# A change to a kernel

A Trainium2 kernel in raw Bass. Each change is traced through the code before it is run; then its result is given, and at the end why.

## The inputs

The reference program's inputs, by name, type and shape:

~~~text
x: float32 [32, 128, 256]
ctx_1024: float32 [32, 128, 256]
mask_BxS2_bf1: bool [32, 128]
L0_xattn_ln1_g: float32 [256]
L0_xattn_ln1_b: float32 [256]
L0_xattn_ln2_g: float32 [256]
L0_xattn_ln2_b: float32 [256]
L0_xattn_ln3_g: float32 [256]
L0_xattn_ln3_b: float32 [256]
L0_xattn_a1_wq: float32 [256, 256]
L0_xattn_a1_wk: float32 [256, 256]
L0_xattn_a1_wv: float32 [256, 256]
L0_xattn_a1_wo: float32 [256, 256]
L0_xattn_a1_bo: float32 [256]
L0_xattn_a2_wq: float32 [256, 256]
L0_xattn_a2_wk: float32 [256, 256]
L0_xattn_a2_wv: float32 [256, 256]
L0_xattn_a2_wo: float32 [256, 256]
L0_xattn_a2_bo: float32 [256]
L0_xattn_ff_w1: float32 [256, 2048]
L0_xattn_ff_b1: float32 [2048]
L0_xattn_ff_w2: float32 [1024, 256]
L0_xattn_ff_b2: float32 [256]
L0_xattn_d_q1: float32 [1]
L0_xattn_d_k1: float32 [1]
L0_xattn_d_v1: float32 [1]
L0_xattn_d_w1: float32 [1]
L0_xattn_d_q2: float32 [1]
L0_xattn_d_k2: float32 [1]
L0_xattn_d_v2: float32 [1]
L0_xattn_d_w2: float32 [1]
L1_xattn_Wq: float32 [256, 1024]
L1_xattn_Wk: float32 [256, 1024]
L1_xattn_Wv: float32 [256, 1024]
L1_xattn_Wo: float32 [1024, 256]
L1_xattn_ln_gamma: float32 [256]
L1_xattn_ln_beta: float32 [256]
~~~

## The kernel

This version passes the check below. Parts that the changes do not touch are left out, as marked.

~~~python
from contextlib import ExitStack
import concourse.bass as bass
from concourse import mybir
ALU = mybir.AluOpType
ACT = mybir.ActivationFunctionType
F32 = mybir.dt.float32
BF16 = mybir.dt.bfloat16
U8 = mybir.dt.uint8
AX = mybir.AxisListType
P = 128
B = 32
D = 256
KD = D // P
H = 16
DH = D // H
HW = 64
# ... lines 17 to 19 left out
BANK = 512
# ... lines 21 to 24 left out
CONST = dict(ident=0, cos=128, sin=192, cosq=256, sinq=320, even=384, odd=385, magic=386, mhalf=387, low=388, high=389,
# ... lines 26 to 28 left out
def wait_from(eng, sem, count):
    if not isinstance(count, int) or count > 0:
        eng.wait_ge(sem, count)
def live(b, n=B):
    return not isinstance(b, int) or 0 <= b < n
def upto(count, most):
    return min(count, most) if isinstance(count, int) else count
# ... lines 36 to 45 left out
def quantised_attention(nc, sh, name, wq, wk, wv, wo, gcol, bcol, dcol, bias, ctx_dram, first_inputs, weights_in):
# ... lines 47 to 51 left out
    with stack:
        xs, ident, cst, col, row = sh.xs, sh.ident, sh.cst, sh.col, sh.row
        magic = cst[:, CONST["magic"]:CONST["magic"] + 1]
        stats = [sb(f"stats{i}", [P, 6]) for i in range(2)]
        mv = [sb(f"mv{i}", [P, 2]) for i in range(2)]
        rstd = [sb(f"rstd{i}", [P, 2]) for i in range(2)]
        xn = [sb(f"xn{i}", [P, D]) for i in range(2)]
        hT = [sb(f"hT{i}", [P, KD, P]) for i in range(2)]
        cT = [sb(f"cT{i}", [P, KD, P]) for i in range(2)] if ctx_dram is not None else None
        qkvm = [sb(f"qkvm{i}", [P, 3 * D]) for i in range(2)]
        low = sb("low", [P, 3 * D], BF16)
        qT = [sb(f"qT{i}", [P, KD, P], BF16) for i in range(2)]
        kT = [sb(f"kT{i}", [P, KD, 2, P], BF16) for i in range(2)]
# ... lines 65 to 70 left out
        rows = [sb(f"rows{i}", [P, 4, H]) for i in range(2)]
        o = [sb(f"o{i}", [P, D]) for i in range(2)]
        oT = [sb(f"oT{i}", [P, KD, P]) for i in range(2)]
        sc = sb("sc", [P, 8])
        bank_ln, bank_qk, bank_v, bank_o = sh.bank[0], sh.bank[1], sh.bank[2], sh.bank[7]
# ... lines 76 to 78 left out
        stats_ready = sem("stats_ready")
        rstd_ready = sem("rstd_ready")
        xn_ready = sem("xn_ready")
        xnT_done = sem("xnT_done")
        hT_ready = sem("hT_ready")
        ctx_in = [sem(f"ctx_in{i}") for i in range(2)]
        qk_done = sem("qk_done")
        v_done = sem("v_done")
        qkm_ready = sem("qkm_ready")
        vm_ready = sem("vm_ready")
        clip_ready = sem("clip_ready")
# ... lines 90 to 93 left out
        exp_ready = sem("exp_ready")
        row_ready = sem("row_ready")
        y_ready = sem("y_ready")
        yT_done = sem("yT_done")
        ym_ready = sem("ym_ready")
        pT_ready = sem("pT_ready")
        av_done = sem("av_done")
        o_ready = sem("o_ready")
        oT_done = sem("oT_done")
        oT_ready = sem("oT_ready")
        proj_done = sem("proj_done")
        biased = sem("biased")
# ... lines 106 to 112 stand in the diff
            if ctx_dram is None:
                return
            def step(t, r):
                b = t + 1
                if live(b):
                    wait_from(sp, v_done, b - 1)
                    sp.dma_start(cT[(r + 1) % 2][:, :, :].rearrange("p k t -> p (k t)"),
                                 ctx_dram[bass.ds(b * P, P), :]).then_inc(ctx_in[(r + 1) % 2], 16)
            pipeline(sp, step, FIRST, LAST, LOOP, UNROLL, ROUNDS)
        @block.vector
        def _(dve):
            dve.wait_ge(sh.consts_in, sh.CONSTS)
            d = col[:, dcol:dcol + 4]
            dve.reciprocal(sc[:, 0:3], d[:, 0:3]).then_inc(steps_ready, 1)
            dve.tensor_tensor(sc[:, 3:4], d[:, 0:1], d[:, 1:2], ALU.mult).then_inc(steps_ready, 1)
            dve.tensor_tensor(sc[:, 4:5], d[:, 2:3], d[:, 3:4], ALU.mult).then_inc(steps_ready, 1)
            dve.wait_ge(steps_ready, 3)
            dve.tensor_scalar(sc[:, 3:4], sc[:, 3:4], DH ** -0.5, None, ALU.mult).then_inc(steps_ready, 1)
            def step(t, r):
                b = t + 1
                if live(b):
                    p = (r + 1) % 2
                    dve.wait_ge(rstd_ready, 2 * b + 2)
# ... lines 136 to 155 stand in the diff
                        dve.wait_ge(scores_done, 4 * b + g + 1)
                        dve.tensor_reduce(mx[p][:, 4 * g:4 * g + 4],
                                          bank_s[g % 2][:, :].rearrange("q (h k) -> q h k", h=4),
                                          AX.X, ALU.max).then_inc(max_ready, 1)
                def subtract(g):
                    b, p = t - 1, (r - 1) % 2
                    if live(b):
                        dve.wait_ge(max_ready, 4 * b + g + 1)
                        if g == 0:
                            wait_from(dve, y_ready, 2 * (b - 1))
                        dve.tensor_tensor(e[p][:, 4 * g:4 * g + 4, :],
                                          bank_s[g % 2][:, :].rearrange("q (h k) -> q h k", h=4),
                                          mx[p][:, 4 * g:4 * g + 4, None].to_broadcast([P, 4, P]),
                                          ALU.subtract).then_inc(sub_ready, 1)
                def clip_probs(g):
                    b, p = t - 3, (r - 3) % 2
                    if live(b):
                        dve.wait_ge(ym_ready, 4 * b + g + 1)
                        if g == 0:
                            wait_from(dve, av_done, b - 1)
# ... lines 176 to 186 stand in the diff
                row_max(3)
                subtract(2)
                clip_probs(3)
                subtract(3)
                b = t
                if live(b):
                    p = r % 2
                    dve.wait_ge(qkm_ready, 2 * b + 2)
                    dve.wait_ge(vm_ready, b + 1)
                    wait_from(dve, ints_ready, 4 * b)
                    dve.tensor_scalar(low[:, :], qkvm[p][:, :], MAGIC, 127.0, ALU.subtract,
                                      ALU.min).then_inc(clip_ready, 1)
                    dve.wait_ge(clip_ready, b + 1)
                    wait_from(dve, scores_done, 4 * (b - 1))
                    dve.tensor_scalar(qT[p][:, :, :].rearrange("c m t -> c (m t)"), low[:, 0:D], -128.0, None,
                                      ALU.max).then_inc(ints_ready, 1)
                    for n, parity in enumerate(("even", "odd")):
                        c = CONST[parity]
                        dve.tensor_scalar(kT[p][:, :, n, :], low[:, D:2 * D].rearrange("c (m t) -> c m t", m=KD),
                                          -128.0, cst[:, c:c + 1], ALU.max, ALU.mult).then_inc(ints_ready, 1)
# ... lines 207 to 230 stand in the diff
            pool.wait_ge(sh.consts_in, sh.CONSTS)
            def step(t, r):
                b = t - 2
                if live(b):
                    p = r % 2
                    pool.wait_ge(row_ready, 4 * b + 4)
                    wait_from(pool, yT_done, 4 * (b - 1))
                    for n in range(2):
                        hs = slice(8 * n, 8 * n + 8)
                        pool.tensor_tensor(y[p][:, hs, :], e[p][:, hs, :],
                                           rows[p][:, 3, hs, None].to_broadcast([P, 8, P]),
                                           ALU.mult).then_inc(y_ready, 1)
                b = t + 2
                if live(b):
                    p = r % 2
                    pool.wait_ge(stats_ready, 2 * b + 2)
                    wait_from(pool, xn_ready, b - 1)
                    pool.tensor_tensor(rstd[p][:, 0:1], mv[p][:, 1:2],
                                       cst[:, CONST["eps0"]:CONST["eps0"] + 1], ALU.add).then_inc(rstd_ready, 1)
                    pool.wait_ge(rstd_ready, 2 * b + 1)
                    pool.tensor_tensor(rstd[p][:, 1:2], rstd[p][:, 0:1],
                                       cst[:, CONST["mhalf"]:CONST["mhalf"] + 1], ALU.pow).then_inc(rstd_ready, 1)
                b = t + 1
                if live(b):
                    pool.wait_ge(xn_ready, b + 1)
                    pool.tensor_tensor(x_of(b), x_of(b), row[:, bias, :], ALU.add).then_inc(biased, 1)
            pipeline(pool, step, FIRST, LAST, LOOP, UNROLL, ROUNDS)
        @block.scalar
# ... lines 259 to 281 stand in the diff
                        act.wait_ge(yT_done, 4 * b + g + 1)
                        wait_from(act, pT_ready, 4 * (b - 1) + g + 1)
                        act.activation(ym[:, g, :], bank_t[g % 2][:, :], ACT.Identity,
                                       bias=magic, scale=1.0).then_inc(ym_ready, 1)
                def exponentials(n):
                    b, p = t - 1, (r - 1) % 2
                    if live(b):
                        act.wait_ge(sub_ready, 4 * b + 2 * n + 2)
                        es = e[p][:, 8 * n:8 * n + 8, :].rearrange("q h k -> q (h k)")
                        act.activation(es, es, ACT.Exp, scale=sc[:, 3:4]).then_inc(exp_ready, 1)
                def turned_output():
                    b, p = t - 4, r % 2
                    if live(b):
                        act.wait_ge(oT_done, b + 1)
                        wait_from(act, proj_done, b - 1)
                        act.activation(oT[p][:, :, :].rearrange("c k t -> c (k t)"), bank_o[:, D:2 * D],
                                       ACT.Copy).then_inc(oT_ready, 1)
                def turned_norm():
                    b, p = t + 1, (r + 1) % 2
                    if live(b):
                        act.wait_ge(xnT_done, b + 1)
                        wait_from(act, v_done, b - 1)
                        for n in range(KD):
                            act.activation(hT[p][:, n, :], bank_ln[:, n * P:(n + 1) * P], ACT.Identity,
# ... lines 306 to 318 stand in the diff
            for s, n in weights_in:
# ... lines 320 to 328 stand in the diff
                    for s in range(H):
                        h = s % 4 // 2 * 8 + s // 4 * 2 + s % 2
# ... lines 331 to 356 stand in the diff
                        if g == 0:
                            pe.wait_ge(ints_ready, 4 * b + 3)
                        wait_from(pe, sub_ready, 4 * b + g - 1)
                        q = slice(32 * g, 32 * g + 32)
                        for m in range(KD):
                            mm = pe.matmul(bank_s[g % 2][:, m * 2 * P:(m + 1) * 2 * P], qT[p][q, m, :],
                                           kT[p][q, m, :, :].rearrange("c n k -> c (n k)"), start=True, stop=True)
                        mm.then_inc(scores_done, 1)
                def transpose_probs(g):
                    b, p = t - 3, (r - 3) % 2
                    if live(b):
                        pe.wait_ge(y_ready, 2 * b + g // 2 + 1)
                        wait_from(pe, ym_ready, 4 * b + g - 1)
                        for n in range(4):
                            mm = pe.transpose(bank_t[g % 2][:, n * P:(n + 1) * P], y[p][:, 4 * g + n, :], ident)
                        mm.then_inc(yT_done, 1)
                def turn_output():
                    b, p = t - 4, r % 2
                    if live(b):
                        pe.wait_ge(o_ready, b + 1)
                        for n in range(KD):
# ... lines 378 to 390 stand in the diff
                    b, p = t + 1, (r + 1) % 2
# ... lines 392 to 411 stand in the diff
def gated_feed_forward(nc, sh, w1, w2, weights_in):
    stack = ExitStack()
    def sb(n, shape, dt=F32):
        return stack.enter_context(nc.sbuf_tensor(f"ff_{n}", shape, dt))
    def sem(n):
        return stack.enter_context(nc.semaphore(f"ff_{n}"))
    with stack:
        xs, ident, cst, col, row = sh.xs, sh.ident, sh.cst, sh.col, sh.row
        PAIRS, T2 = B // 2, 2 * P
        M = FF // P
        gcol, bcol, b1 = COLS["ln3_g"], COLS["ln3_b"], COLS["ff_b1"]
        stats = [sb(f"stats{i}", [P, 2, 6]) for i in range(2)]
        mv = [sb(f"mv{i}", [P, 2, 2]) for i in range(2)]
        rstd = [sb(f"rstd{i}", [P, 2, 2]) for i in range(2)]
        xn = [sb(f"xn{i}", [P, 2, D]) for i in range(2)]
        hT = [sb(f"hT{i}", [P, KD, T2]) for i in range(2)]
        gl = [sb(f"gl{i}", [P, T2]) for i in range(4)]
        gated = [sb(f"gated{i}", [P, M, T2]) for i in range(2)]
        bank_ln, bank_h, bank_y = sh.bank[0], sh.bank[1:5], sh.bank[5:7]
        stats_ready = sem("stats_ready")
        rstd_ready = sem("rstd_ready")
        xn_ready = sem("xn_ready")
        xnT_done = sem("xnT_done")
        hT_ready = sem("hT_ready")
# ... lines 436 to 439 left out
        biased = sem("biased")
        resid_done = sem("resid_done")
        def x_of(b):
            return xs[:, bass.ds(b * (2 * D), 2 * D)]
        FIRST, LAST, LOOP, UNROLL, ROUNDS = -2, PAIRS + 1, 3, 2, 5
        block = stack.enter_context(nc.Block())
        @block.vector
        def _(dve):
            def step(t, r):
                b = t + 1
                if live(b, PAIRS):
                    p = (r + 1) % 2
                    dve.wait_ge(rstd_ready, 2 * b + 2)
                    wait_from(dve, xnT_done, b - 1)
                    for u in range(2):
                        dve.tensor_scalar(xn[p][:, u, :], xs[:, bass.ds(b * (2 * D) + u * D, D)], mv[p][:, u, 0:1],
                                          rstd[p][:, u, 1:2], ALU.subtract, ALU.mult).then_inc(xn_ready, 1)
                b = t
                if live(b, PAIRS):
                    p = r % 2
                    wait_from(dve, down_done, b - 1)
                    for m in range(M):
                        dve.wait_ge(gelu_ready, M * b + m + 1)
                        dve.scalar_tensor_tensor(gated[p][:, m, :], bank_h[m % 4][:, T2:2 * T2],
                                                 col[:, b1 + m:b1 + m + 1], gl[m % 4][:, :], ALU.add,
                                                 ALU.mult).then_inc(gated_ready, 1)
                b = t + 2
                if live(b, PAIRS):
                    p = r % 2
                    for u in range(2):
                        dve.bn_stats(stats[p][:, u, :], xs[:, bass.ds(b * (2 * D) + u * D, D)]).then_inc(stats_ready, 1)
                    wait_from(dve, rstd_ready, 2 * (b - 1))
                    wait_from(dve, xn_ready, 2 * (b - 1))
                    dve.wait_ge(stats_ready, 4 * b + 2)
                b = t - 1
                if live(b, PAIRS):
                    dve.wait_ge(down_done, b + 1)
                    dve.wait_ge(biased, b + 1)
                    dve.tensor_tensor(x_of(b), bank_y[(r - 1) % 2][:, :], x_of(b), ALU.add).then_inc(resid_done, 1)
                b = t + 2
                if live(b, PAIRS):
                    for u in range(2):
                        dve.bn_aggr(mv[p][:, u, :], stats[p][:, u, :]).then_inc(stats_ready, 1)
            pipeline(dve, step, FIRST, LAST, LOOP, UNROLL, ROUNDS)
        @block.gpsimd
        def _(pool):
            def step(t, r):
                b = t + 2
                if live(b, PAIRS):
                    p = r % 2
                    pool.wait_ge(stats_ready, 4 * b + 4)
                    wait_from(pool, xn_ready, 2 * (b - 1))
                    pool.tensor_tensor(rstd[p][:, :, 0], mv[p][:, :, 1],
                                       cst[:, CONST["eps0"]:CONST["eps0"] + 1].to_broadcast([P, 2]),
                                       ALU.add).then_inc(rstd_ready, 1)
                    pool.wait_ge(rstd_ready, 2 * b + 1)
                    pool.tensor_tensor(rstd[p][:, :, 1], rstd[p][:, :, 0],
                                       cst[:, CONST["mhalf"]:CONST["mhalf"] + 1].to_broadcast([P, 2]),
                                       ALU.pow).then_inc(rstd_ready, 1)
                b = t + 1
                if live(b, PAIRS):
                    pool.wait_ge(xn_ready, 2 * b + 2)
                    x2 = x_of(b).rearrange("p (u d) -> p u d", u=2)
                    pool.tensor_tensor(x2, x2, row[:, None, ROWS["ff_b2"], :].to_broadcast([P, 2, D]),
                                       ALU.add).then_inc(biased, 1)
            pipeline(pool, step, FIRST, LAST, LOOP, UNROLL, ROUNDS)
        @block.scalar
        def _(act):
            def step(t, r):
                b = t
                if live(b, PAIRS):
                    for m in range(M):
                        act.wait_ge(up_done, M * b + m + 1)
                        wait_from(act, gated_ready, M * b + m - 3)
                        act.activation(gl[m % 4][:, :], bank_h[m % 4][:, 0:T2], ACT.Gelu,
                                       bias=col[:, b1 + M + m:b1 + M + m + 1], scale=1.0).then_inc(gelu_ready, 1)
                b = t + 1
                if live(b, PAIRS):
# ... lines 518 to 520 left out
                    for k in range(KD):
                        act.activation(hT[p][:, k, :], bank_ln[:, k * T2:(k + 1) * T2], ACT.Identity,
                                       bias=col[:, bcol + k:bcol + k + 1],
                                       scale=col[:, gcol + k:gcol + k + 1]).then_inc(hT_ready, 1)
            pipeline(act, step, FIRST, LAST, LOOP, UNROLL, ROUNDS)
        @block.tensor
        def _(pe):
            for s, n in weights_in:
                pe.wait_ge(s, n)
            def step(t, r):
                b = t
                if live(b, PAIRS):
                    p = r % 2
                    pe.wait_ge(hT_ready, 2 * b + 2)
                    for m in range(M):
                        wait_from(pe, gated_ready, M * b + m - 3)
                        for n, c in enumerate((FF + m * P, m * P)):
                            for k in range(KD):
                                mm = pe.matmul(bank_h[m % 4][:, n * T2:(n + 1) * T2], w1[:, k, c:c + P],
                                               hT[p][:, k, :], start=(k == 0), stop=(k == KD - 1))
                        mm.then_inc(up_done, 1)
                b = t + 1
                if live(b, PAIRS):
                    p = (r + 1) % 2
                    pe.wait_ge(xn_ready, 2 * b + 2)
                    wait_from(pe, hT_ready, 2 * b)
                    for k in range(KD):
                        for u in range(2):
                            mm = pe.transpose(bank_ln[:, k * T2 + u * P:k * T2 + (u + 1) * P],
                                              xn[p][:, u, k * P:(k + 1) * P], ident)
                    mm.then_inc(xnT_done, 1)
                b = t - 1
                if live(b, PAIRS):
                    p = (r - 1) % 2
                    pe.wait_ge(gated_ready, M * (b + 1))
                    wait_from(pe, resid_done, b - 1)
                    for u in range(2):
                        for m in range(M):
                            mm = pe.matmul(bank_y[p][:, u * D:(u + 1) * D], gated[p][:, m, u * P:(u + 1) * P],
                                           w2[:, m, :], start=(m == 0), stop=(m == M - 1))
                    mm.then_inc(down_done, 1)
            pipeline(pe, step, FIRST, LAST, LOOP, UNROLL, ROUNDS)
def rotary_attention(nc, sh, wq, wk, wv, wo, ctx_dram, maskT_dram, maskrow_dram, neg_dram, out, weights_in):
# ... lines 564 to 568 left out
    with stack:
        xs, ident, cst, row = sh.xs, sh.ident, sh.cst, sh.row
        KE = E // P
        HB = BANK // HW
        mask_u8 = sb("mask_u8", [P, B], U8)
        maskrow_u8 = sb("maskrow_u8", [3, B * P], U8)
        mcol = sb("mcol", [P, B])
        neg3 = sb("neg3", [3, 1])
        maskrow = sb("maskrow", [P, B * P], BF16)
        ones = sb("ones", [P, P], BF16)
        xc = [sb(f"xc{i}", [P, D]) for i in range(2)]
        xT = [sb(f"xT{i}", [P, KD, P]) for i in range(2)]
        cT = [sb(f"cT{i}", [P, KD, P]) for i in range(2)]
# ... lines 582 to 591 left out
        rows = [sb(f"rows{i}", [P, 2, H]) for i in range(2)]
        o = sb("o", [P, E])
        oT = sb("oT", [P, KE, P])
        z = [sb(f"z{i}", [P, D]) for i in range(2)]
        stats = sb("stats", [P, 6])
        mv = [sb(f"mv{i}", [P, 2]) for i in range(2)]
# ... lines 598 to 606 left out
        ctx_in = [sem(f"ctx_in{i}") for i in range(2)]
# ... lines 608 to 611 left out
        qk_done = sem("qk_done")
# ... lines 613 to 615 left out
        v_done = sem("v_done")
# ... lines 617 to 623 left out
        exp_ready = sem("exp_ready")
        row_ready = sem("row_ready")
        av_done = sem("av_done")
        o_ready = sem("o_ready")
        proj_done = sem("proj_done")
        z_ready = sem("z_ready")
        stats_ready = sem("stats_ready")
        rstd_ready = sem("rstd_ready")
        xn_ready = sem("xn_ready")
        fin_ready = sem("fin_ready")
        stored = [sem(f"stored{i}") for i in range(2)]
        def x_of(b):
            return xs[:, bass.ds(b * D, D)]
        S_TR, S_SC, S_AV, S_LN = 1, 2, 3, 4
        QK_T, P_T, O_T = 4, 4, 2
        def transposed(t):
            if isinstance(t, int):
                done = lambda k: min(max(t - k, 0), B)
# ... lines 642 to 650 left out
        def pair_count(b, r, parity):
            return (b - parity) // 2 * 16 + 16 if isinstance(b, int) else (b - parity) * 8 + 16
        FIRST, LAST, LOOP, UNROLL, ROUNDS = -1, B + S_LN + 2, 6, 4, 6
        block = stack.enter_context(nc.Block())
        @block.sync
        def _(sp):
# ... lines 657 to 660 left out
            def step(t, r):
                b = t + 1
                if live(b):
                    wait_from(sp, v_done, 2 * (b - 1))
                    sp.dma_start(cT[(r + 1) % 2][:, :, :].rearrange("p k t -> p (k t)"),
                                 ctx_dram[bass.ds(b * P, P), :]).then_inc(ctx_in[(r + 1) % 2], 16)
# ... lines 667 to 671 left out
            pipeline(sp, step, FIRST, LAST, LOOP, UNROLL, ROUNDS)
            for s in stored:
                sp.wait_ge(s, B // 2 * 16)
        @block.vector
        def _(dve):
# ... lines 677 to 681 left out
            dve.tensor_scalar(maskrow[0:3, :], maskrow_u8[:, :], 1.0, neg3[:, 0:1], ALU.subtract,
                              ALU.mult).then_inc(setup, 1)
            dve.wait_ge(setup, 4)
            def step(t, r):
                b = t + 1
                if live(b):
                    wait_from(dve, xT_done, b - 1)
                    dve.tensor_copy(xc[(r + 1) % 2][:, :], x_of(b)).then_inc(xc_ready, 1)
                b = t - S_AV
                if live(b):
                    p = (r - S_AV) % 2
                    dve.wait_ge(exp_ready, 2 * b + 2)
                    dve.tensor_reduce(rows[p][:, 0, :], e[p][:, :, :], AX.X, ALU.add).then_inc(row_ready, 1)
                    dve.wait_ge(row_ready, 2 * b + 1)
                    wait_from(dve, o_ready, 2 * (b - 1))
                    dve.reciprocal(rows[p][:, 1, :], rows[p][:, 0, :]).then_inc(row_ready, 1)
                b = t
                if live(b):
# ... lines 700 to 702 left out
                    dve.tensor_scalar(tabk[p][:, :, :].rearrange("p a d -> p (a d)"), cst[:, c:c + 2 * HW],
                                      mcol[:, bass.ds(b, 1)], None, ALU.mult).then_inc(tabk_ready, 1)
                def rope(n):
# ... lines 706 to 711 left out
                    dve.wait_ge(qk_done, 4 * b + n + 1)
# ... lines 713 to 715 left out
                    dve.tensor_tensor(r1[n % 2][:, :].rearrange("p (h d) -> p h d", h=HB),
                                      bank[:, :].rearrange("p (h d) -> p h d", h=HB),
                                      tab[:, None, 0, :].to_broadcast([P, HB, HW]), ALU.mult).then_inc(r1_ready, 1)
                    dve.tensor_tensor(r2[n % 2][:, :].rearrange("p (h i two) -> p h i two", h=HB, two=2),
                                      bank[:, :].rearrange("p (h i two) -> p h i two", h=HB, two=2)[:, :, :, ::-1],
                                      tab[:, 1, :].rearrange("p (i two) -> p i two", two=2)[:, None, :, :]
                                      .to_broadcast([P, HB, HW // 2, 2]), ALU.mult).then_inc(r2_ready, 1)
                def row_max(g):
                    b, p = t - S_SC, (r - S_SC) % 2
                    if live(b):
                        dve.wait_ge(scores_done, 4 * b + g + 1)
                        dve.tensor_reduce(mx[p][:, 4 * g:4 * g + 4],
                                          bank_s[g % 2][:, :].rearrange("q (h k) -> q h k", h=4),
                                          AX.X, ALU.max).then_inc(max_ready, 1)
# ... lines 730 to 750 left out
                if live(b):
                    p = (r - S_AV) % 2
                    for n in range(2):
                        dve.wait_ge(av_done, 2 * b + n + 1)
                        if n == 0:
                            dve.wait_ge(row_ready, 2 * b + 2)
                        dve.tensor_tensor(o[:, n * BANK:(n + 1) * BANK].rearrange("q (h d) -> q h d", h=HB),
                                          bank_p[2][:, :].rearrange("q (h d) -> q h d", h=HB),
                                          rows[p][:, 1, HB * n:HB * n + HB, None].to_broadcast([P, HB, HW]),
                                          ALU.mult).then_inc(o_ready, 1)
                b = t - S_AV
                if live(b):
                    p = (r - S_AV) % 2
                    dve.wait_ge(proj_done, b + 1)
                    wait_from(dve, xn_ready, b - 1)
                    dve.tensor_tensor(z[p][:, :], bank_x[:, 0:D], x_of(b), ALU.add).then_inc(z_ready, 1)
                    dve.wait_ge(z_ready, b + 1)
                    wait_from(dve, stats_ready, 2 * b)
                    dve.bn_stats(stats[:, :], z[p][:, :]).then_inc(stats_ready, 1)
                    dve.wait_ge(stats_ready, 2 * b + 1)
                b = t - S_LN
                if live(b):
                    p = (r - S_LN) % 2
                    dve.wait_ge(rstd_ready, 2 * b + 2)
                    if not isinstance(b, int) or b >= 2:
                        dve.wait_ge(stored[p], pair_count(b - 2, r, p))
                    dve.tensor_scalar(fin[p][:, :], z[p][:, :], mv[p][:, 0:1], rstd[p][:, 1:2],
                                      ALU.subtract, ALU.mult).then_inc(xn_ready, 1)
                b = t - S_AV
                if live(b):
                    dve.bn_aggr(mv[(r - S_AV) % 2][:, :], stats[:, :]).then_inc(stats_ready, 1)
            pipeline(dve, step, FIRST, LAST, LOOP, UNROLL, ROUNDS)
        @block.gpsimd
        def _(pool):
            def step(t, r):
                def rope_sum(n):
                    b, p = t, r % 2
                    if live(b):
# ... lines 789 to 791 left out
                        pool.tensor_tensor(roped[p][:, n % 2, half * BANK:(half + 1) * BANK], r1[n % 2][:, :],
                                           r2[n % 2][:, :], ALU.add).then_inc(rope_ready, 1)
# ... lines 794 to 796 left out
                if live(b):
                    p = (r - S_LN) % 2
                    pool.wait_ge(xn_ready, b + 1)
                    pool.tensor_tensor(fin[p][:, :], fin[p][:, :], row[:, ROWS["gamma"], :],
                                       ALU.mult).then_inc(fin_ready, 1)
                    pool.wait_ge(fin_ready, 2 * b + 1)
                    pool.tensor_tensor(fin[p][:, :], fin[p][:, :], row[:, ROWS["beta"], :],
                                       ALU.add).then_inc(fin_ready, 1)
                b = t - S_AV
                if live(b):
                    p = (r - S_AV) % 2
                    pool.wait_ge(stats_ready, 2 * b + 2)
                    wait_from(pool, xn_ready, b - 1)
                    pool.tensor_tensor(rstd[p][:, 0:1], mv[p][:, 1:2],
                                       cst[:, CONST["eps1"]:CONST["eps1"] + 1], ALU.add).then_inc(rstd_ready, 1)
                    pool.wait_ge(rstd_ready, 2 * b + 1)
                    pool.tensor_tensor(rstd[p][:, 1:2], rstd[p][:, 0:1],
                                       cst[:, CONST["mhalf"]:CONST["mhalf"] + 1], ALU.pow).then_inc(rstd_ready, 1)
            pipeline(pool, step, FIRST, LAST, LOOP, UNROLL, ROUNDS)
        @block.scalar
        def _(act):
            low = cst[:, CONST["low"]:CONST["low"] + 1]
            high = cst[:, CONST["high"]:CONST["high"] + 1]
            def step(t, r):
                def values(n):
                    b = t
                    if live(b):
                        act.wait_ge(v_done, 2 * b + n + 1)
                        if n == 0:
                            wait_from(act, av_done, 2 * (b - 3))
                        act.activation(v[r % 4][:, n * BANK:(n + 1) * BANK], bank_p[2][:, :],
                                       ACT.Copy).then_inc(v_ready, 1)
                def transposed_bank(n, use):
# ... lines 830 to 832 left out
                    if kind == "qk":
# ... lines 834 to 837 left out
                        if i < 2:
                            act.activation(qT[p][:, pieces, :].rearrange("c m t -> c (m t)"), bank[:, :],
                                           ACT.Copy).then_inc(t_read, 1)
                        else:
                            act.activation(kT[p][:, 0, pieces, :].rearrange("c m t -> c (m t)"), bank[:, :],
                                           ACT.Copy, scale=low).then_inc(k_odd, 1)
                            act.activation(kT[p][:, 1, pieces, :].rearrange("c m t -> c (m t)"), bank[:, :],
                                           ACT.Copy, scale=high).then_inc(t_read, 1)
                    elif kind == "p":
                        b = t - S_AV
                        if i == 0:
                            wait_from(act, av_done, 2 * b)
                        act.activation(pT[:, 4 * i:4 * i + 4, :].rearrange("k h q -> k (h q)"), bank[:, :],
                                       ACT.Copy).then_inc(t_read, 1)
                    else:
                        b = t - S_AV
                        if i == 0:
                            wait_from(act, proj_done, b)
                        act.activation(oT[:, 4 * i:4 * i + 4, :].rearrange("c m t -> c (m t)"), bank[:, :],
# ... lines 857 to 885 left out
        def _(pe):
# ... lines 887 to 889 left out
            def step(t, r):
                def project_qk(n):
                    b, p = t, r % 2
                    if not live(b):
                        return
                    w, src = ((wq, xT[p]), (wk, cT[p]))[n % 2]
                    half = n // 2 * BANK
                    if n == 0:
                        pe.wait_ge(xT_ready, b + 1)
                    if n == 1:
                        pe.wait_ge(ctx_in[p], pair_count(b, r, p))
                    wait_from(pe, r2_ready, 4 * b + n - 1)
                    for k in range(KD):
                        mm = pe.matmul(bank_p[n % 2][:, :], src[:, k, :], w[:, k, half:half + BANK],
                                       start=(k == 0), stop=(k == KD - 1))
                    mm.then_inc(qk_done, 1)
                def project_v(n):
                    b, p = t, r % 2
                    if not live(b):
                        return
                    wait_from(pe, v_ready, 2 * b + n)
                    wait_from(pe, o_ready, 2 * (b - S_AV))
                    for k in range(KD):
                        mm = pe.matmul(bank_p[2][:, :], cT[p][:, k, :], wv[:, k, n * BANK:(n + 1) * BANK],
                                       start=(k == 0), stop=(k == KD - 1))
                    mm.then_inc(v_done, 1)
                def scores(g):
# ... lines 917 to 924 left out
                    for n in range(4):
                        h = 4 * g + n
                        mm = pe.matmul(bank_s[g % 2][:, n * P:(n + 1) * P], qT[p][:, h // 2, :],
                                       kT[p][:, h % 2, h // 2, :], start=False, stop=(n == 3))
                    mm.then_inc(scores_done, 1)
                def transpose_bank(n, use):
# ... lines 931 to 933 left out
                    for j in range(4):
                        if kind == "qk":
# ... lines 936 to 939 left out
                            src = roped[p][:, i // 2, c:c + P]
                        elif kind == "p":
# ... lines 942 to 944 left out
                            src = e[p][:, 4 * i + j, :]
                        else:
# ... lines 947 to 949 left out
                            src = o[:, (4 * i + j) * P:(4 * i + j + 1) * P]
                        mm = pe.transpose(bank[:, j * P:(j + 1) * P], src, ident)
# ... lines 952 to 973 left out
                if live(b):
# ... lines 975 to 977 left out
                    for k in range(KD):
                        mm = pe.transpose(bank_x[:, k * P:(k + 1) * P], xc[(r + 1) % 2][:, k * P:(k + 1) * P], ident)
                    mm.then_inc(xT_done, 1)
                b = t - S_AV
                if live(b):
                    for n in range(2):
# ... lines 984 to 987 left out
                        for i in range(HB):
                            h = HB * n + i
                            mm = pe.matmul(bank_p[2][:, i * HW:(i + 1) * HW], pT[:, h, :],
# ... lines 991 to 997 left out
                    for k in range(KE):
                        mm = pe.matmul(bank_x[:, 0:D], oT[:, k, :], wo[:, k, :], start=(k == 0), stop=(k == KE - 1))
                    mm.then_inc(proj_done, 1)
            pipeline(pe, step, FIRST, LAST, LOOP, UNROLL, ROUNDS)
def build(nc, a, out, phases=("a1", "a2", "ff", "rot")):
    with ExitStack() as whole:
        sh = Shared()
        sh.bank = [whole.enter_context(nc.psum_tensor(f"bank{i}", [P, BANK], F32)) for i in range(8)]
# ... lines 1006 to 1021 left out
        sh.consts_in = whole.enter_context(nc.semaphore("consts_in"))
# ... lines 1023 to 1043 left out
        def first_inputs(b):
            return {0: [(x_in[0], 16)], XCHUNK: [(x_in[1], 16)]}.get(b, [])
# ... lines 1046 to 1074 left out
def layout(inputs):
# ... lines 1076 to 1081 left out
    rows = [l0["a1_bo"], l0["a2_bo"], l0["ff_b2"], l1["ln_gamma"], l1["ln_beta"]]
# ... lines 1083 to 1127 left out
~~~

## The check

Each version is built for the chip and then run in the instruction-level simulator with its race detector on. The run must end, and the outputs must be finite and agree with the reference within bounds. A version can fail by a data race, a semaphore race, a deadlock, NaN or inf, wrong values, a read of memory that it has not written, or a refusal by the build. The simulator fills memory that was never written with NaN and refuses most reads of bytes that still belong to an earlier tile. The race detector takes semaphore waits and drains, with what follows from them, as order. Queue order serves between TensorE's matmuls and transposes, except in the row-tile case below; on another engine it does not order a compute instruction's write after an earlier compute instruction's read, whatever the distance. It also counts as data races, when nothing orders them, two engines on one PSUM bank and 32-partition quadrant, reads included; two matmuls from different row tiles of one tiling mode into one bank and quadrant; and two Pool instructions in which different Q7 cores both read or both write the same 16 partitions, the cores being counted from each operand's start partition. A wait on an engine's compute instruction covers its earlier compute instructions. Most reads of SBUF or PSUM bytes last written under another tensor's name are refused, padding included.

## Change 1, to the kernel above

~~~diff
--- before.py
+++ after.py
@@ -106,7 +106,7 @@
         resid_done = sem("resid_done")
         def x_of(b):
             return xs[:, bass.ds(b * D, D)]
-        FIRST, LAST, LOOP, UNROLL, ROUNDS = -2, B + 4, 6, 4, 6
+        FIRST, LAST, LOOP, UNROLL, ROUNDS = -2, B + 5, 6, 4, 6
         block = stack.enter_context(nc.Block())
         @block.sync
         def _(sp):
@@ -136,20 +136,24 @@
                     wait_from(dve, xnT_done, b - 1)
                     dve.tensor_scalar(xn[p][:, :], x_of(b), mv[p][:, 0:1], rstd[p][:, 1:2],
                                       ALU.subtract, ALU.mult).then_inc(xn_ready, 1)
-                b = t - 2
-                if live(b):
-                    p = r % 2
-                    dve.wait_ge(exp_ready, 2 * b + 2)
-                    wait_from(dve, y_ready, 2 * (b - 1))
-                    dve.tensor_reduce(rows[p][:, 0, :], e[p][:, :, :], AX.X, ALU.add).then_inc(row_ready, 1)
-                    dve.wait_ge(row_ready, 4 * b + 1)
-                    dve.tensor_scalar(rows[p][:, 1, :], rows[p][:, 0, :], d[:, 3:4], None,
-                                      ALU.mult).then_inc(row_ready, 1)
-                    dve.wait_ge(row_ready, 4 * b + 2)
-                    dve.reciprocal(rows[p][:, 2, :], rows[p][:, 1, :]).then_inc(row_ready, 1)
-                    dve.wait_ge(row_ready, 4 * b + 3)
-                    dve.tensor_scalar(rows[p][:, 3, :], rows[p][:, 2, :], 0.0, None,
-                                      ALU.max).then_inc(row_ready, 1)
+                def denominators(n):
+                    b, p = t - 2, r % 2
+                    if not live(b):
+                        return
+                    src, dst = rows[p][:, max(n - 1, 0), :], rows[p][:, n, :]
+                    if n == 0:
+                        dve.wait_ge(exp_ready, 2 * b + 2)
+                        wait_from(dve, y_ready, 2 * (b - 1))
+                        ins = dve.tensor_reduce(dst, e[p][:, :, :], AX.X, ALU.add)
+                    else:
+                        dve.wait_ge(row_ready, 4 * b + n)
+                        if n == 1:
+                            ins = dve.tensor_scalar(dst, src, d[:, 3:4], None, ALU.mult)
+                        elif n == 2:
+                            ins = dve.reciprocal(dst, src)
+                        else:
+                            ins = dve.tensor_scalar(dst, src, 0.0, None, ALU.max)
+                    ins.then_inc(row_ready, 1)
                 def row_max(g):
                     b, p = t - 1, (r - 1) % 2
                     if live(b):
@@ -176,11 +180,32 @@
                         dve.tensor_scalar(pT[p][:, 4 * g:4 * g + 4, :].rearrange("k h q -> k (h q)"),
                                           ym[:, g, :], MAGIC, 255.0,
                                           ALU.subtract, ALU.min).then_inc(pT_ready, 1)
+                denominators(0)
                 row_max(0)
+                denominators(1)
                 clip_probs(0)
+                denominators(2)
                 row_max(1)
+                denominators(3)
                 subtract(0)
                 clip_probs(1)
+                b = t + 2
+                if live(b):
+                    if isinstance(b, int):
+                        for s, n in first_inputs(b):
+                            dve.wait_ge(s, n)
+                    dve.bn_stats(stats[r % 2][:, :], x_of(b)).then_inc(stats_ready, 1)
+                    dve.wait_ge(stats_ready, 2 * b + 1)
+                    wait_from(dve, rstd_ready, 2 * (b - 1))
+                    wait_from(dve, xn_ready, b - 1)
+                b = t - 5
+                if live(b):
+                    dve.wait_ge(proj_done, b + 1)
+                    dve.wait_ge(biased, b + 1)
+                    dve.tensor_tensor(x_of(b), bank_ln[:, D:2 * D], x_of(b), ALU.add).then_inc(resid_done, 1)
+                b = t + 2
+                if live(b):
+                    dve.bn_aggr(mv[r % 2][:, :], stats[r % 2][:, :]).then_inc(stats_ready, 1)
                 row_max(2)
                 subtract(1)
                 clip_probs(2)
@@ -207,24 +232,6 @@
                     wait_from(dve, av_done, b - 3)
                     dve.tensor_scalar(v[r % 4][:, :], low[:, 2 * D:3 * D], -128.0, None,
                                       ALU.max).then_inc(ints_ready, 1)
-                b = t + 2
-                if live(b):
-                    p = r % 2
-                    if isinstance(b, int):
-                        for s, n in first_inputs(b):
-                            dve.wait_ge(s, n)
-                    dve.bn_stats(stats[p][:, :], x_of(b)).then_inc(stats_ready, 1)
-                    dve.wait_ge(stats_ready, 2 * b + 1)
-                    wait_from(dve, rstd_ready, 2 * (b - 1))
-                    wait_from(dve, xn_ready, b - 1)
-                b = t - 4
-                if live(b):
-                    dve.wait_ge(proj_done, b + 1)
-                    dve.wait_ge(biased, b + 1)
-                    dve.tensor_tensor(x_of(b), bank_v[:, 0:D], x_of(b), ALU.add).then_inc(resid_done, 1)
-                b = t + 2
-                if live(b):
-                    dve.bn_aggr(mv[p][:, :], stats[p][:, :]).then_inc(stats_ready, 1)
             pipeline(dve, step, FIRST, LAST, LOOP, UNROLL, ROUNDS)
         @block.gpsimd
         def _(pool):
@@ -259,23 +266,26 @@
         def _(act):
             act.wait_ge(steps_ready, 4)
             def step(t, r):
-                b = t - 4
-                if live(b):
-                    p = r % 2
-                    act.wait_ge(av_done, b + 1)
-                    wait_from(act, oT_done, b - 1)
-                    act.activation(o[p][:, :], bank_o[:, 0:D], ACT.Copy, scale=sc[:, 4:5]).then_inc(o_ready, 1)
-                b = t
-                if live(b):
-                    p = r % 2
-                    act.wait_ge(qk_done, b + 1)
-                    wait_from(act, clip_ready, b - 1)
-                    for n in range(2):
-                        act.activation(qkvm[p][:, n * D:(n + 1) * D], bank_qk[:, n * D:(n + 1) * D], ACT.Identity,
-                                       bias=magic, scale=sc[:, n:n + 1]).then_inc(qkm_ready, 1)
-                    act.wait_ge(v_done, b + 1)
-                    act.activation(qkvm[p][:, 2 * D:3 * D], bank_v[:, 0:D], ACT.Identity,
-                                   bias=magic, scale=sc[:, 2:3]).then_inc(vm_ready, 1)
+                def round_qk():
+                    b, p = t, r % 2
+                    if live(b):
+                        act.wait_ge(qk_done, b + 1)
+                        wait_from(act, clip_ready, b - 1)
+                        for n in range(2):
+                            act.activation(qkvm[p][:, n * D:(n + 1) * D], bank_qk[:, n * D:(n + 1) * D],
+                                           ACT.Identity, bias=magic, scale=sc[:, n:n + 1]).then_inc(qkm_ready, 1)
+                def round_v():
+                    b, p = t, r % 2
+                    if live(b):
+                        act.wait_ge(v_done, b + 1)
+                        act.activation(qkvm[p][:, 2 * D:3 * D], bank_v[:, 0:D], ACT.Identity,
+                                       bias=magic, scale=sc[:, 2:3]).then_inc(vm_ready, 1)
+                def scaled_output():
+                    b, p = t - 4, r % 2
+                    if live(b):
+                        act.wait_ge(av_done, b + 1)
+                        wait_from(act, oT_done, b - 1)
+                        act.activation(o[p][:, :], bank_o[:, 0:D], ACT.Copy, scale=sc[:, 4:5]).then_inc(o_ready, 1)
                 def round_probs(g):
                     b = t - 3
                     if live(b):
@@ -306,13 +316,16 @@
                                            bias=col[:, bcol + n:bcol + n + 1],
                                            scale=col[:, gcol + n:gcol + n + 1]).then_inc(hT_ready, 1)
                 round_probs(0)
-                turned_output()
+                round_qk()
                 round_probs(1)
+                round_v()
                 exponentials(0)
+                scaled_output()
                 round_probs(2)
                 turned_norm()
                 round_probs(3)
                 exponentials(1)
+                turned_output()
             pipeline(act, step, FIRST, LAST, LOOP, UNROLL, ROUNDS)
         @block.tensor
         def _(pe):
@@ -320,9 +333,34 @@
                 pe.wait_ge(s, n)
             pe.wait_ge(sh.consts_in, sh.CONSTS)
             def step(t, r):
-                b = t - 4
-                if live(b):
-                    p = r % 2
+                def project_qk():
+                    b, p = t, r % 2
+                    if not live(b):
+                        return
+                    pe.wait_ge(hT_ready, 2 * b + 2)
+                    wait_from(pe, qkm_ready, 2 * b)
+                    for n, (w, src) in enumerate(((wq, hT[p]), (wk, hT[p] if cT is None else cT[p]))):
+                        if n == 1 and cT is not None:
+                            pe.wait_ge(ctx_in[p], ctx_count(b, r))
+                        for m in range(KD):
+                            for k in range(KD):
+                                mm = pe.matmul(bank_qk[:, n * D + m * P:n * D + (m + 1) * P],
+                                               w[:, k, m * P:(m + 1) * P], src[:, k, :],
+                                               start=(k == 0), stop=(k == KD - 1))
+                    mm.then_inc(qk_done, 1)
+                def project_v():
+                    b, p = t, r % 2
+                    if not live(b):
+                        return
+                    kv = hT[p] if cT is None else cT[p]
+                    wait_from(pe, vm_ready, b)
+                    for k in range(KD):
+                        mm = pe.matmul(bank_v[:, 0:D], kv[:, k, :], wv[:, k, :], start=(k == 0), stop=(k == KD - 1))
+                    mm.then_inc(v_done, 1)
+                def apply_probs():
+                    b, p = t - 4, r % 2
+                    if not live(b):
+                        return
                     pe.wait_ge(pT_ready, 4 * b + 4)
                     pe.wait_ge(ints_ready, 4 * b + 4)
                     wait_from(pe, oT_ready, b)
@@ -331,26 +369,6 @@
                         mm = pe.matmul(bank_o[:, h * DH:(h + 1) * DH], pT[p][:, s, :],
                                        v[r % 4][:, h * DH:(h + 1) * DH], start=True, stop=True)
                     mm.then_inc(av_done, 1)
-                b = t
-                if live(b):
-                    p = r % 2
-                    kv = hT[p] if cT is None else cT[p]
-                    pe.wait_ge(hT_ready, 2 * b + 2)
-                    wait_from(pe, qkm_ready, 2 * b)
-                    for n, (w, src) in enumerate(((wq, hT[p]), (wk, kv))):
-                        if n == 1 and cT is not None:
-                            pe.wait_ge(ctx_in[p], ctx_count(b, r))
-                        for m in range(KD):
-                            for k in range(KD):
-                                mm = pe.matmul(bank_qk[:, n * D + m * P:n * D + (m + 1) * P],
-                                               w[:, k, m * P:(m + 1) * P], src[:, k, :],
-                                               start=(k == 0), stop=(k == KD - 1))
-                    mm.then_inc(qk_done, 1)
-                    wait_from(pe, vm_ready, b)
-                    wait_from(pe, resid_done, b - 4)
-                    for k in range(KD):
-                        mm = pe.matmul(bank_v[:, 0:D], kv[:, k, :], wv[:, k, :], start=(k == 0), stop=(k == KD - 1))
-                    mm.then_inc(v_done, 1)
                 def scores(g):
                     b, p = t - 1, (r - 1) % 2
                     if live(b):
@@ -378,13 +396,13 @@
                             mm = pe.transpose(bank_o[:, D + n * P:D + (n + 1) * P], o[p][:, n * P:(n + 1) * P], ident)
                         mm.then_inc(oT_done, 1)
                 def project_output():
-                    b, p = t - 4, r % 2
+                    b, p = t - 5, (r - 5) % 2
                     if live(b):
                         pe.wait_ge(oT_ready, b + 1)
-                        pe.wait_ge(vm_ready, upto(b + 5, B))
+                        pe.wait_ge(hT_ready, upto(2 * b + 12, 2 * B))
                         wait_from(pe, resid_done, b)
                         for k in range(KD):
-                            mm = pe.matmul(bank_v[:, 0:D], oT[p][:, k, :], wo[:, k, :], start=(k == 0),
+                            mm = pe.matmul(bank_ln[:, D:2 * D], oT[p][:, k, :], wo[:, k, :], start=(k == 0),
                                            stop=(k == KD - 1))
                         mm.then_inc(proj_done, 1)
                 def turn_norm():
@@ -392,20 +410,24 @@
                     if live(b):
                         pe.wait_ge(xn_ready, b + 1)
                         wait_from(pe, hT_ready, 2 * b)
+                        wait_from(pe, resid_done, b - 5)
                         for n in range(KD):
                             mm = pe.transpose(bank_ln[:, n * P:(n + 1) * P], xn[p][:, n * P:(n + 1) * P], ident)
                         mm.then_inc(xnT_done, 1)
                 scores(0)
                 transpose_probs(0)
-                turn_output()
+                project_output()
+                project_qk()
                 scores(1)
                 transpose_probs(1)
-                project_output()
+                project_v()
+                apply_probs()
                 scores(2)
                 transpose_probs(2)
                 turn_norm()
                 scores(3)
                 transpose_probs(3)
+                turn_output()
             def ctx_count(b, r):
                 return (b - r % 2) // 2 * 16 + 16 if isinstance(b, int) else (b - r % 2) * 8 + 16
             pipeline(pe, step, FIRST, LAST, LOOP, UNROLL, ROUNDS)
~~~

### Trace

1. Hunks in order.
 - `LAST` goes from `B + 4` to `B + 5`.
 - DVE: the row-sum chain is split into `denominators(0..3)` (`rows`, `row_ready`). Statistics (t+2) and residual (now t-5, reading `bank_ln[:, D:2 * D]`) move between `clip_probs(1)` and `row_max(2)`.
 - ACT: blocks become `round_qk`, `round_v` and `scaled_output`; `turned_output` moves last.
 - PE: `project_qk`, `project_v` and `apply_probs` become functions. `project_v` drops `wait_from(pe, resid_done, b - 4)`. `project_output` runs block t-5 into `bank_ln[:, D:2 * D]` behind `hT_ready`. `turn_norm` gains `wait_from(pe, resid_done, b - 5)`. `turn_output` moves last.

2. Bounds. The deepest stage is t-5, so block 31 needs t=36. The gated phase, whose deepest printed stage is t-1 with `LAST = PAIRS + 1`, suggests an exclusive end, so t=36 is the last step. `pipeline` is left out. From its constants the loop covers t=6..29: t-5 is 1..24 and t+2 is 8..31, all live. The symbolic count 2b+12 reaches at most 60, below 64, so the missing clamp in `upto` does no harm there. In the tail, t=32 gives 66, clamped to 64.

3. Bank 0 is now shared by PE, ACT and DVE. Can PE's projection write while ACT reads the norm columns? At step t `project_output` has b=t-5 and `pe.wait_ge(hT_ready, upto(2 * b + 12, 2 * B))`, that is 2t+2: ACT has finished `turned_norm` for blocks 0..t. The next ACT read, block t+1, waits `xnT_done` >= t+2, which PE gives later in step t. At t=5: wait 12, blocks 0..5. At t=20: 42. At t=36: 64.

4. Can `turn_norm` (block t+1) write while DVE reads the projection? Its wait is `resid_done` >= t-4, which covers the residual of block t-5, the one just projected. At t=4, block 5, no wait is made, but no projection has run yet. At t=5, block 6 waits for 1. DVE against ACT follows: ACT reads after `xnT_done`, which follows `resid_done`. From t=31 `turn_norm` is dead, and consecutive projections are kept from the previous residual by `wait_from(pe, resid_done, b)`.

5. Written bits: `start=(k == 0)` clears the whole bank's bits, as the Trainium skill's PSUM page says. Does that break a sum? The two k matmuls run next to each other on PE, with no other bank 0 matmul between, and by step 3 the norm columns have been read. No accumulation is cut.

6. Bank 2: the residual wait is gone from `project_v`. Its users are now PE and ACT `round_v`; the residual reads bank 0. `wait_from(pe, vm_ready, b)` orders PE after ACT's read of block b-1, and `v_done` orders the other way.

7. Bank 7: `apply_probs` writes columns 0..255 after `oT_ready` >= b. ACT's `oT_ready` for b-1 also covers its earlier `scaled_output`. `turn_output` writes 256..511 after `o_ready` >= b+1, so ACT's read of the first half is over. ACT then reads behind `oT_done`. All three edges exist in the new order.

8. `oT` slots: `turned_output` at t writes `oT[r % 2]` for t-4; `project_output` at t+1 reads `(r-5)%2`, the same parity. The overwrite at b waits `proj_done` >= b-1, so block b-2 has been consumed. `o`: `oT_done` >= b-1 covers b-2.

9. Other slots. `pT` for b waits `av_done` >= b-1, freeing b-2. `v[r % 4]` at block t waits `av_done` >= t-3, covering t-4. `hT` at t+1 waits `v_done` >= t, after both reads of block t-1 on PE. `qkvm`: `round_v` has no wait of its own on `clip_ready`, but `round_qk` made it earlier on ACT; DVE reads behind both `qkm_ready` and `vm_ready`.

10. Same-engine hazards on DVE, where queue order does not cover a write after a read. `denominators(0)` waits `y_ready` 2(b-1), so block b-2's `rows` reads are done: Pool had waited `row_ready` 4(b-2)+4, behind all four writes. Each later n waits `row_ready` 4b+n. `mx` for t-1 is rewritten after `exp_ready` of t-2, which follows the subtracts of t-3. `stats[r % 2]`: at the preceding step the wait `stats_ready` >= 2(t+1)+1 includes `bn_aggr` of block t. `mv`: `rstd_ready` 2(t+1) and `xn_ready` t+1 cover Pool's and DVE's reads of block t; these waits moved along with it. The residual's x write waits `biased`, which follows `xn_ready`.

11. Deadlock, for a middle step. `project_output` needs `oT_ready` and `hT_ready` from ACT's step t-1. DVE reaches the residual after `clip_probs(1)`, which needs `round_probs(1)`, which needs `transpose_probs(1)`; on PE that precedes `turn_norm`. `row_max(0)` and `row_max(1)` need scores 0 and 1, also earlier. `scores(2)` needs `subtract(0)`, before the residual. So `turn_norm` is released.

12. Onward: is ACT's `exponentials(0)`, placed before `turned_norm`, a cycle? It needs `subtract(1)`, behind `row_max(2)`, which needs `scores(2)`; PE issues that before `turn_norm`. `clip_probs(2)` needs `round_probs(2)`, after `exponentials(0)`, and `subtract(1)` precedes it on DVE. `scores(3)` waits `subtract(1)`. `round_probs(3)` needs `turned_norm` and `transpose_probs(3)`, both reachable; then `clip_probs(3)`, `subtract(3)` and `exponentials(1)`. `scaled_output` feeds `turn_output`, which feeds `turned_output`. DVE's quantising needs `round_qk`, `round_v` and `av_done` t-3, all produced earlier in step t. No cycle.

13. Pool and ends. Pool's y at t needs `denominators(3)` of step t, which waits only on step t's scores 0, 1 and `round_probs(0)`; `transpose_probs` uses y a step later. At t=36 block 31 has `oT_ready` 32 from t=35, and `biased` 32 is long met.

14. Row tiles: `scores(g)` uses different row groups on `bank_s[g % 2]`, ordered by `sub_ready` 4b+g-1, unchanged. Bank 0's matmuls all use 128 rows, so PE queue order serves between them.

15. Operands and names. The residual has one PSUM input and one SBUF input on DVE, legal. Score and transpose bank indices are in omitted lines and untouched. `ctx_count` is defined after `step` but before `pipeline` calls it; `d`, `wo` and `cT` are closed over. The residual reads columns written under the same `bank_ln` name. Each semaphore touched is incremented by one engine only, or by its own DMA slot.

16. Forecast: the riskiest access is DVE's read of `bank_ln[:, D:2 * D]` beside PE transposes and ACT reads in that bank. It is closed by `wait_from(pe, resid_done, b - 5)` and the `hT_ready` wait. No fault was found; the version should pass.

Verdict before the run: it passes the check (chance of passing: 93 in 100).

### Result

The version passed the check.

## Why change 1 passed

A near version deadlocked:

~~~text
DeadlockException: Deadlock detected!
simulate(): machine quiescent with 23 timeline(s) still parked — deadlock:
  core 0 I-1011: parked on SemWait { wait: SyncWait { sync_type: semaphore, id: 108, ant_name: Some("a1_stats_ready"), wait_mode: sem_ge_imm, wait_value: Some(16), wait_reg: None }, receive_overhead_ns: 8 }
  core 0 I-1276: parked on SemWait { wait: SyncWait { sync_type: semaphore, id: 116, ant_name: Some("a1_v_done"), wait_mode: sem_ge_imm, wait_value: Some(6), wait_reg: None }, receive_overhead_ns: 8 }
[cut]
~~~

From that version to this one:

~~~diff
--- before.py
+++ after.py
@@ -190,4 +190,21 @@
                 subtract(0)
                 clip_probs(1)
+                b = t + 2
+                if live(b):
+                    if isinstance(b, int):
+                        for s, n in first_inputs(b):
+                            dve.wait_ge(s, n)
+                    dve.bn_stats(stats[r % 2][:, :], x_of(b)).then_inc(stats_ready, 1)
+                    dve.wait_ge(stats_ready, 2 * b + 1)
+                    wait_from(dve, rstd_ready, 2 * (b - 1))
+                    wait_from(dve, xn_ready, b - 1)
+                b = t - 5
+                if live(b):
+                    dve.wait_ge(proj_done, b + 1)
+                    dve.wait_ge(biased, b + 1)
+                    dve.tensor_tensor(x_of(b), bank_ln[:, D:2 * D], x_of(b), ALU.add).then_inc(resid_done, 1)
+                b = t + 2
+                if live(b):
+                    dve.bn_aggr(mv[r % 2][:, :], stats[r % 2][:, :]).then_inc(stats_ready, 1)
                 row_max(2)
                 subtract(1)
@@ -216,22 +233,4 @@
                     dve.tensor_scalar(v[r % 4][:, :], low[:, 2 * D:3 * D], -128.0, None,
                                       ALU.max).then_inc(ints_ready, 1)
-                b = t + 2
-                if live(b):
-                    p = r % 2
-                    if isinstance(b, int):
-                        for s, n in first_inputs(b):
-                            dve.wait_ge(s, n)
-                    dve.bn_stats(stats[p][:, :], x_of(b)).then_inc(stats_ready, 1)
-                    dve.wait_ge(stats_ready, 2 * b + 1)
-                    wait_from(dve, rstd_ready, 2 * (b - 1))
-                    wait_from(dve, xn_ready, b - 1)
-                b = t - 5
-                if live(b):
-                    dve.wait_ge(proj_done, b + 1)
-                    dve.wait_ge(biased, b + 1)
-                    dve.tensor_tensor(x_of(b), bank_v[:, 0:D], x_of(b), ALU.add).then_inc(resid_done, 1)
-                b = t + 2
-                if live(b):
-                    dve.bn_aggr(mv[p][:, :], stats[p][:, :]).then_inc(stats_ready, 1)
             pipeline(dve, step, FIRST, LAST, LOOP, UNROLL, ROUNDS)
         @block.gpsimd
@@ -356,5 +355,4 @@
                     kv = hT[p] if cT is None else cT[p]
                     wait_from(pe, vm_ready, b)
-                    wait_from(pe, resid_done, b - 4)
                     for k in range(KD):
                         mm = pe.matmul(bank_v[:, 0:D], kv[:, k, :], wv[:, k, :], start=(k == 0), stop=(k == KD - 1))
@@ -402,8 +400,8 @@
                     if live(b):
                         pe.wait_ge(oT_ready, b + 1)
-                        pe.wait_ge(vm_ready, upto(b + 5, B))
+                        pe.wait_ge(hT_ready, upto(2 * b + 12, 2 * B))
                         wait_from(pe, resid_done, b)
                         for k in range(KD):
-                            mm = pe.matmul(bank_v[:, 0:D], oT[p][:, k, :], wo[:, k, :], start=(k == 0),
+                            mm = pe.matmul(bank_ln[:, D:2 * D], oT[p][:, k, :], wo[:, k, :], start=(k == 0),
                                            stop=(k == KD - 1))
                         mm.then_inc(proj_done, 1)
@@ -413,4 +411,5 @@
                         pe.wait_ge(xn_ready, b + 1)
                         wait_from(pe, hT_ready, 2 * b)
+                        wait_from(pe, resid_done, b - 5)
                         for n in range(KD):
                             mm = pe.transpose(bank_ln[:, n * P:(n + 1) * P], xn[p][:, n * P:(n + 1) * P], ident)
~~~

The easiest place to break is the residual of block t-5. PE issues its projection early in step t, and a later PE instruction of the same step must wait for DVE to read it.

In the near version that instruction was `project_v`, with `wait_from(pe, resid_done, b - 4)`. DVE issued the residual at the end of its step, behind `row_max(2)` and `dve.wait_ge(vm_ready, b + 1)`. PE issues `scores(2)` only after `project_v`, and `vm_ready` needs that same `project_v`. The cycle first closes at t=5, where PE wants `resid_done` 1.

The message fits t=5. `a1_stats_ready` 16 is Pool's wait for block 7, whose `bn_stats` stood at the same late place. `a1_v_done` 6 is likely ACT's wait in `round_v` for block 5; the message names no engine.

Here the projection lies in `bank_ln[:, D:2 * D]`, so `project_v` has no residual wait. The wait sits in `turn_norm`, `wait_from(pe, resid_done, b - 5)`. DVE issues the residual before `row_max(2)`, needing from step t only PE work issued before `turn_norm`. `hT_ready` 2t+2 keeps the projection behind ACT's reads.

The older kernel waited too, but its `project_output` followed `project_v`, so the wait concerned the previous step's residual.

The trace in hindsight. The forecast was right. Steps 11 and 12 decided it: they place the residual behind `clip_probs(1)` and ahead of `row_max(2)`, so `turn_norm` is released. Steps 3 and 4 close the bank 0 sharing; the recounted values 12, 42, 64 and the wait t-4 hold. Step 2 infers the exclusive end and the range t=6..29 from constants, since `pipeline` is left out, and step 14 leans on bank names bound in omitted lines. The pass settles, for the simulator, the end of the loop and the absence of a cycle; bank 0 on a chip is not run.

To carry over. When a pipelined consumer's wait is placed on an in-order producer queue, check that the consumer's instruction stands, on its own queue, before anything that needs work the producer issues after that wait. Moving the buffer to another bank moves the wait, so recheck both orders together.
